# A first hand-synchronised version of the whole DLRM tower: table lookups split between one-hot matmuls and gathers, a symmetric pair product over rotated sums, and the three top layers

A Trainium2 kernel in raw Bass, reviewed for correctness before it was run.

## The reference

~~~python
import numpy as np
import jax
import jax.numpy as jnp
def _softmax(x, axis=-1):
    return jax.nn.softmax(x, axis=axis)
def _gelu(x):
    return jax.nn.gelu(x, approximate=True)
def _silu(x):
    return jax.nn.silu(x)
def _sigmoid(x):
    return jax.nn.sigmoid(x)
def _layernorm(x, axis=-1, eps=1e-05):
    m = jnp.mean(x, axis=axis, keepdims=True)
    v = jnp.var(x, axis=axis, keepdims=True)
    return (x - m) / jnp.sqrt(v + eps)
def _scatter_add(tgt, idx, src, axis=0):
    return tgt.at[idx].add(src)
def _segment_sum(src, seg, n):
    return jax.ops.segment_sum(src, seg, n)
kernel_name = 'mk_dlrm_tower_d1_rec_r8_8b0d45'
def setup_inputs(seed: int=0):
    np.random.seed(seed)
    _w = jnp.asarray
    def _rec_inputs():
        import jax
        import jax.numpy as jnp
        _tk = jax.random.key(seed)
        dense_ctx = jax.random.normal(jax.random.fold_in(_tk, 190), (2048, 16), jnp.float32)
        ids = jnp.stack([jax.random.randint(jax.random.fold_in(_tk, 200 + f), (2048,), 0, v, jnp.int32) for f, v in enumerate([12500, 125000, 1000, 1250, 125000, 1000, 125000, 1000, 1000, 1250, 1250, 12500, 1000, 12500, 1000, 1250, 1250, 1250, 1250, 1000, 1000, 12500, 1000, 1000, 1250, 12500, 12500, 1250, 1000, 1000, 1000, 12500, 1000, 1250, 1250, 1000, 1250, 1000, 1000])], axis=1)
        tbl_0 = 0.05 * jax.random.normal(jax.random.fold_in(_tk, 500 + 0), (12500, 64), jnp.float32)
        tbl_1 = 0.05 * jax.random.normal(jax.random.fold_in(_tk, 500 + 1), (125000, 64), jnp.float32)
        tbl_2 = 0.05 * jax.random.normal(jax.random.fold_in(_tk, 500 + 2), (1000, 64), jnp.float32)
        tbl_3 = 0.05 * jax.random.normal(jax.random.fold_in(_tk, 500 + 3), (1250, 64), jnp.float32)
        tbl_4 = 0.05 * jax.random.normal(jax.random.fold_in(_tk, 500 + 4), (125000, 64), jnp.float32)
        tbl_5 = 0.05 * jax.random.normal(jax.random.fold_in(_tk, 500 + 5), (1000, 64), jnp.float32)
        tbl_6 = 0.05 * jax.random.normal(jax.random.fold_in(_tk, 500 + 6), (125000, 64), jnp.float32)
        tbl_7 = 0.05 * jax.random.normal(jax.random.fold_in(_tk, 500 + 7), (1000, 64), jnp.float32)
        tbl_8 = 0.05 * jax.random.normal(jax.random.fold_in(_tk, 500 + 8), (1000, 64), jnp.float32)
        tbl_9 = 0.05 * jax.random.normal(jax.random.fold_in(_tk, 500 + 9), (1250, 64), jnp.float32)
        tbl_10 = 0.05 * jax.random.normal(jax.random.fold_in(_tk, 500 + 10), (1250, 64), jnp.float32)
        tbl_11 = 0.05 * jax.random.normal(jax.random.fold_in(_tk, 500 + 11), (12500, 64), jnp.float32)
        tbl_12 = 0.05 * jax.random.normal(jax.random.fold_in(_tk, 500 + 12), (1000, 64), jnp.float32)
        tbl_13 = 0.05 * jax.random.normal(jax.random.fold_in(_tk, 500 + 13), (12500, 64), jnp.float32)
        tbl_14 = 0.05 * jax.random.normal(jax.random.fold_in(_tk, 500 + 14), (1000, 64), jnp.float32)
        tbl_15 = 0.05 * jax.random.normal(jax.random.fold_in(_tk, 500 + 15), (1250, 64), jnp.float32)
        tbl_16 = 0.05 * jax.random.normal(jax.random.fold_in(_tk, 500 + 16), (1250, 64), jnp.float32)
        tbl_17 = 0.05 * jax.random.normal(jax.random.fold_in(_tk, 500 + 17), (1250, 64), jnp.float32)
        tbl_18 = 0.05 * jax.random.normal(jax.random.fold_in(_tk, 500 + 18), (1250, 64), jnp.float32)
        tbl_19 = 0.05 * jax.random.normal(jax.random.fold_in(_tk, 500 + 19), (1000, 64), jnp.float32)
        tbl_20 = 0.05 * jax.random.normal(jax.random.fold_in(_tk, 500 + 20), (1000, 64), jnp.float32)
        tbl_21 = 0.05 * jax.random.normal(jax.random.fold_in(_tk, 500 + 21), (12500, 64), jnp.float32)
        tbl_22 = 0.05 * jax.random.normal(jax.random.fold_in(_tk, 500 + 22), (1000, 64), jnp.float32)
        tbl_23 = 0.05 * jax.random.normal(jax.random.fold_in(_tk, 500 + 23), (1000, 64), jnp.float32)
        tbl_24 = 0.05 * jax.random.normal(jax.random.fold_in(_tk, 500 + 24), (1250, 64), jnp.float32)
        tbl_25 = 0.05 * jax.random.normal(jax.random.fold_in(_tk, 500 + 25), (12500, 64), jnp.float32)
        tbl_26 = 0.05 * jax.random.normal(jax.random.fold_in(_tk, 500 + 26), (12500, 64), jnp.float32)
        tbl_27 = 0.05 * jax.random.normal(jax.random.fold_in(_tk, 500 + 27), (1250, 64), jnp.float32)
        tbl_28 = 0.05 * jax.random.normal(jax.random.fold_in(_tk, 500 + 28), (1000, 64), jnp.float32)
        tbl_29 = 0.05 * jax.random.normal(jax.random.fold_in(_tk, 500 + 29), (1000, 64), jnp.float32)
        tbl_30 = 0.05 * jax.random.normal(jax.random.fold_in(_tk, 500 + 30), (1000, 64), jnp.float32)
        tbl_31 = 0.05 * jax.random.normal(jax.random.fold_in(_tk, 500 + 31), (12500, 64), jnp.float32)
        tbl_32 = 0.05 * jax.random.normal(jax.random.fold_in(_tk, 500 + 32), (1000, 64), jnp.float32)
        tbl_33 = 0.05 * jax.random.normal(jax.random.fold_in(_tk, 500 + 33), (1250, 64), jnp.float32)
        tbl_34 = 0.05 * jax.random.normal(jax.random.fold_in(_tk, 500 + 34), (1250, 64), jnp.float32)
        tbl_35 = 0.05 * jax.random.normal(jax.random.fold_in(_tk, 500 + 35), (1000, 64), jnp.float32)
        tbl_36 = 0.05 * jax.random.normal(jax.random.fold_in(_tk, 500 + 36), (1250, 64), jnp.float32)
        tbl_37 = 0.05 * jax.random.normal(jax.random.fold_in(_tk, 500 + 37), (1000, 64), jnp.float32)
        tbl_38 = 0.05 * jax.random.normal(jax.random.fold_in(_tk, 500 + 38), (1000, 64), jnp.float32)
        _rk = jax.random.fold_in(_tk, 7)
        W_top1 = 0.0606339 * jax.random.normal(jax.random.fold_in(_tk, 801), (272, 512), jnp.float32)
        W_top2 = 0.0441942 * jax.random.normal(jax.random.fold_in(_tk, 802), (512, 256), jnp.float32)
        W_top3 = 0.0625 * jax.random.normal(jax.random.fold_in(_tk, 803), (256, 1), jnp.float32)
        b_top1 = jnp.zeros((512,), jnp.float32)
        b_top2 = jnp.zeros((256,), jnp.float32)
        return (dense_ctx, ids, tbl_0, tbl_1, tbl_2, tbl_3, tbl_4, tbl_5, tbl_6, tbl_7, tbl_8, tbl_9, tbl_10, tbl_11, tbl_12, tbl_13, tbl_14, tbl_15, tbl_16, tbl_17, tbl_18, tbl_19, tbl_20, tbl_21, tbl_22, tbl_23, tbl_24, tbl_25, tbl_26, tbl_27, tbl_28, tbl_29, tbl_30, tbl_31, tbl_32, tbl_33, tbl_34, tbl_35, tbl_36, tbl_37, tbl_38, W_top1, b_top1, W_top2, b_top2, W_top3)
    dense_ctx, ids, tbl_0, tbl_1, tbl_2, tbl_3, tbl_4, tbl_5, tbl_6, tbl_7, tbl_8, tbl_9, tbl_10, tbl_11, tbl_12, tbl_13, tbl_14, tbl_15, tbl_16, tbl_17, tbl_18, tbl_19, tbl_20, tbl_21, tbl_22, tbl_23, tbl_24, tbl_25, tbl_26, tbl_27, tbl_28, tbl_29, tbl_30, tbl_31, tbl_32, tbl_33, tbl_34, tbl_35, tbl_36, tbl_37, tbl_38, W_top1, b_top1, W_top2, b_top2, W_top3 = _rec_inputs()
    def _L0_rec_setup():
        import jax, jax.numpy as jnp
        import numpy as np
        key = jax.random.key(seed)
        k1, k2 = jax.random.split(key)
        B, F, E, O = (2048, 39, 64, 256)
        inputs = jax.random.normal(k1, (B, F, E), dtype=jnp.float32)
        p_weight = jax.random.normal(k2, (E * E, O), dtype=jnp.float32) * 0.01
        return {'inputs': inputs, 'p_weight': p_weight}
    _L0_rec_all = _L0_rec_setup()
    _L0_rec_in = {k: v for k, v in _L0_rec_all.items() if k in ('p_weight',)}
    del _L0_rec_all
    return {'dense_ctx': dense_ctx, 'ids': ids, 'tbl_0': tbl_0, 'tbl_1': tbl_1, 'tbl_2': tbl_2, 'tbl_3': tbl_3, 'tbl_4': tbl_4, 'tbl_5': tbl_5, 'tbl_6': tbl_6, 'tbl_7': tbl_7, 'tbl_8': tbl_8, 'tbl_9': tbl_9, 'tbl_10': tbl_10, 'tbl_11': tbl_11, 'tbl_12': tbl_12, 'tbl_13': tbl_13, 'tbl_14': tbl_14, 'tbl_15': tbl_15, 'tbl_16': tbl_16, 'tbl_17': tbl_17, 'tbl_18': tbl_18, 'tbl_19': tbl_19, 'tbl_20': tbl_20, 'tbl_21': tbl_21, 'tbl_22': tbl_22, 'tbl_23': tbl_23, 'tbl_24': tbl_24, 'tbl_25': tbl_25, 'tbl_26': tbl_26, 'tbl_27': tbl_27, 'tbl_28': tbl_28, 'tbl_29': tbl_29, 'tbl_30': tbl_30, 'tbl_31': tbl_31, 'tbl_32': tbl_32, 'tbl_33': tbl_33, 'tbl_34': tbl_34, 'tbl_35': tbl_35, 'tbl_36': tbl_36, 'tbl_37': tbl_37, 'tbl_38': tbl_38, 'W_top1': W_top1, 'b_top1': b_top1, 'W_top2': W_top2, 'b_top2': b_top2, 'W_top3': W_top3, 'L0_rec_p_weight': _L0_rec_in['p_weight']}
def reference(dense_ctx, ids, tbl_0, tbl_1, tbl_2, tbl_3, tbl_4, tbl_5, tbl_6, tbl_7, tbl_8, tbl_9, tbl_10, tbl_11, tbl_12, tbl_13, tbl_14, tbl_15, tbl_16, tbl_17, tbl_18, tbl_19, tbl_20, tbl_21, tbl_22, tbl_23, tbl_24, tbl_25, tbl_26, tbl_27, tbl_28, tbl_29, tbl_30, tbl_31, tbl_32, tbl_33, tbl_34, tbl_35, tbl_36, tbl_37, tbl_38, W_top1, b_top1, W_top2, b_top2, W_top3, L0_rec_p_weight):
    import jax
    import jax.numpy as jnp
    def _L0_rec_ref(inputs, p_weight):
        import jax, jax.numpy as jnp
        import numpy as np
        B, F, E = inputs.shape
        f_sigma = jnp.sum(inputs, axis=1)
        p = (f_sigma[:, :, None] * f_sigma[:, None, :]).reshape(B, E * E)
        return p @ p_weight
    e = jnp.stack([tbl_0[ids[:, 0]], tbl_1[ids[:, 1]], tbl_2[ids[:, 2]], tbl_3[ids[:, 3]], tbl_4[ids[:, 4]], tbl_5[ids[:, 5]], tbl_6[ids[:, 6]], tbl_7[ids[:, 7]], tbl_8[ids[:, 8]], tbl_9[ids[:, 9]], tbl_10[ids[:, 10]], tbl_11[ids[:, 11]], tbl_12[ids[:, 12]], tbl_13[ids[:, 13]], tbl_14[ids[:, 14]], tbl_15[ids[:, 15]], tbl_16[ids[:, 16]], tbl_17[ids[:, 17]], tbl_18[ids[:, 18]], tbl_19[ids[:, 19]], tbl_20[ids[:, 20]], tbl_21[ids[:, 21]], tbl_22[ids[:, 22]], tbl_23[ids[:, 23]], tbl_24[ids[:, 24]], tbl_25[ids[:, 25]], tbl_26[ids[:, 26]], tbl_27[ids[:, 27]], tbl_28[ids[:, 28]], tbl_29[ids[:, 29]], tbl_30[ids[:, 30]], tbl_31[ids[:, 31]], tbl_32[ids[:, 32]], tbl_33[ids[:, 33]], tbl_34[ids[:, 34]], tbl_35[ids[:, 35]], tbl_36[ids[:, 36]], tbl_37[ids[:, 37]], tbl_38[ids[:, 38]]], axis=1)
    z = _L0_rec_ref(e, L0_rec_p_weight)
    z = z.reshape(z.shape[0], -1)
    h = jnp.concatenate([z, dense_ctx], axis=1)
    h = jnp.maximum(h @ W_top1 + b_top1, 0.0)
    h = jnp.maximum(h @ W_top2 + b_top2, 0.0)
    y = h @ W_top3
    return y
_drawn_inputs = setup_inputs
def setup_inputs(seed=0):
    import zlib
    import numpy as np
    out = dict(_drawn_inputs(seed))
    spreads = {'b_top1': (0.0, 0.1), 'b_top2': (0.0, 0.1)}
    factors = {}
    for name, (base, spread) in spreads.items():
        noise = np.random.default_rng([zlib.crc32(name.encode()), seed]).standard_normal(out[name].shape)
        drawn = base * np.exp(spread * noise) if base else spread * noise
        out[name] = jnp.asarray(drawn.astype(out[name].dtype))
    for name, factor in factors.items():
        out[name] = (out[name] * factor).astype(out[name].dtype)
    return out
~~~

## The kernel

A first version; none has passed the check yet.

The kernel sums 39 embedding rows per sample. Twenty small tables stay in SBUF as three bf16 parts and are read by one-hot matmuls on TensorE, while the other nineteen are gathered by indirect DMA. The outer product of the sum with itself is folded by symmetry: each unordered pair (i, j) is formed once from rotated transposes, against the combined weight W[i,j] + W[j,i] built from `wa` and `wb`. The top layers then run feature-major on chunks of 512 samples, with every engine in its own instruction stream and all ordering done by counting semaphores.

~~~python
import concourse.bass as bass
from concourse import mybir
from contextlib import ExitStack
BATCH = 2048
EMB = 64
OUTER = 256
HID1 = 512
HID2 = 256
DENSE = 16
P = 128
TILES = BATCH // P
CHUNK_TILES = 4
CHUNKS = TILES // CHUNK_TILES
CB = CHUNK_TILES * P
ROWS_P = 125
SMALL_J, MID_J = 8, 10
N_SMALL, N_MID = 16, 4
N_HOT = N_SMALL + N_MID
KT_CHUNK = N_SMALL * SMALL_J + N_MID * MID_J
PARTS = 3
SLOTS = MID_J
AHEAD = SMALL_J
STAGES = 4
ROTS = EMB // 2
PAIR_TILES = ROTS // 2 + 1
TURN = ROTS // 2
PRODS = 3
def split_tables(rows):
    small = [f for f, r in enumerate(rows) if r == SMALL_J * ROWS_P][:N_SMALL]
    mid = [f for f, r in enumerate(rows) if r == MID_J * ROWS_P][:N_MID]
    hot = small + mid
    return hot, [f for f in range(len(rows)) if f not in hot]
def pair_pieces(d0):
    cut = [0] + ([TURN] if d0 == 0 else []) + [EMB - d0 - TURN + 1]
    out = [(a, b - a, [(0, TURN, 0)]) for a, b in zip(cut, cut[1:])]
    for i in range(cut[-1], min(EMB, EMB - d0)):
        n = EMB - d0 - i
        out.append((i, 1, [(0, n, 0), (n, TURN - n, EMB)]))
    if d0:
        out.append((EMB - d0, d0, [(0, TURN, EMB)]))
    return out
PIECES = {TURN: pair_pieces(TURN), 0: pair_pieces(0)}
def tower(nc, dense_ctx, ids, tables, w1, b1, w2, b2, w3, w_pair, eye, row_of, out):
    fp32, bf16, fp16, i32 = mybir.dt.float32, mybir.dt.bfloat16, mybir.dt.float16, mybir.dt.int32
    ALU = mybir.AluOpType
    ACT = mybir.ActivationFunctionType
    AX = mybir.AxisListType
    FIELDS = len(tables)
    hot, cold = split_tables([t.shape[0] for t in tables])
    COLD = len(cold)
    J = [SMALL_J] * N_SMALL + [MID_J] * N_MID
    KT0 = [sum(J[:n]) for n in range(N_HOT)]
    with ExitStack() as ctx:
        def sb(name, shape, dt):
            return ctx.enter_context(nc.sbuf_tensor(name, shape, dt))
        def ps(name, shape):
            return ctx.enter_context(nc.psum_tensor(name, shape, fp32))
        def sem(name):
            return ctx.enter_context(nc.semaphore(name))
        ids_sb = sb("ids_sb", [P, TILES, FIELDS], i32)
        index = sb("index", [P, 2 * CHUNK_TILES, FIELDS], i32)
        ids_hot = sb("ids_hot", [P, CHUNKS * N_HOT + 2, CHUNK_TILES], fp16)
        eye_sb = sb("eye_sb", [P, P], fp32)
        eye_h = sb("eye_h", [P, P], fp16)
        row_sb = sb("row_sb", [P, SMALL_J + MID_J], fp32)
        stage = sb("stage", [P, STAGES, MID_J * EMB], fp32)
        rest = sb("rest", [P, 2, MID_J * EMB], fp32)
        parts = sb("parts", [P, KT_CHUNK, PARTS, EMB], bf16)
        parts_flat = parts[:, :, :, :].rearrange("p k s e -> p (k s e)")
        gathered = sb("gathered", [P, 2 * CHUNK_TILES, COLD, EMB], fp32)
        ids_bc = sb("ids_bc", [P, 2, CB], fp16)
        onehot = sb("onehot", [P, SLOTS, CB], bf16)
        wa = sb("wa", [P, PAIR_TILES, OUTER], fp32)
        late = sb("late", [P, PAIR_TILES * OUTER], fp32)
        wb = late[:, :].rearrange("p (k o) -> p k o", k=PAIR_TILES)
        z_sb = late[:, 0:2 * CB].rearrange("p (m b) -> p m b", m=2)
        h1_sb = late[:, 2 * CB:6 * CB].rearrange("p (m b) -> p m b", m=4)
        h2_sb = late[:, 6 * CB:8 * CB].rearrange("p (m b) -> p m b", m=2)
        w1_sb = sb("w1_sb", [P, OUTER // P, HID1], fp32)
        w1d_sb = sb("w1d_sb", [DENSE, HID1], fp32)
        w2_sb = sb("w2_sb", [P, HID1 // P, HID2], fp32)
        w3_sb = sb("w3_sb", [P, HID2 // P], fp32)
        b1_sb = sb("b1_sb", [P, HID1 // P], fp32)
        b2_sb = sb("b2_sb", [P, HID2 // P], fp32)
        dense_sb = sb("dense_sb", [P, TILES, DENSE], fp32)
        dense_t = sb("dense_t", [DENSE, TILES * P], fp32)
        hot_sum = sb("hot_sum", [P, CHUNK_TILES, EMB], fp32)
        cold_sum = sb("cold_sum", [P, CHUNK_TILES, EMB], fp32)
        s_ext = sb("s_ext", [P, CHUNK_TILES, 3, EMB], fp32)
        s_row = s_ext[:, :, :, :].rearrange("p t c e -> p t (c e)")
        s_rep = sb("s_rep", [P, CB], fp32)
        prod = sb("prod", [P, PRODS, CB], fp32)
        y_sb = sb("y_sb", [P, TILES], fp32)
        acc_ps = ps("acc_ps", [P, 2, 512])
        bc_ps = ps("bc_ps", [P, 2, 512])
        rot_ps = ps("rot_ps", [P, 2, 512])
        z_ps = ps("z_ps", [P, 2, 512])
        ids_landed = sem("ids_landed")
        index_landed = [sem(f"index_landed{i}") for i in range(2 * CHUNK_TILES)]
        const_landed = sem("const_landed")
        table_landed = [sem(f"table_landed{i}") for i in range(STAGES)]
        weight_landed = sem("weight_landed")
        pair_w_landed = sem("pair_w_landed")
        tile_landed = [sem(f"tile_landed{i}") for i in range(2 * CHUNK_TILES)]
        out_landed = sem("out_landed")
        ids_hot_ready = sem("ids_hot_ready")
        eye_h_ready = sem("eye_h_ready")
        hi_ready = sem("hi_ready")
        rest_ready = sem("rest_ready")
        mid_ready = sem("mid_ready")
        lo_ready = sem("lo_ready")
        dense_tr = sem("dense_tr")
        dense_ready = sem("dense_ready")
        bc_done = sem("bc_done")
        bc_copied = sem("bc_copied")
        hot_ready = sem("hot_ready")
        hot_free = sem("hot_free")
        wb_cleared = sem("wb_cleared")
        pair_w_ready = sem("pair_w_ready")
        hot_summed = sem("hot_summed")
        slot_free = sem("slot_free")
        s_ready = sem("s_ready")
        rep_done = sem("rep_done")
        rep_copied = sem("rep_copied")
        rot_done = sem("rot_done")
        prod_ready = sem("prod_ready")
        prod_used = sem("prod_used")
        z_copied = sem("z_copied")
        h1_done = sem("h1_done")
        h1_ready = sem("h1_ready")
        h2_done = sem("h2_done")
        h2_ready = sem("h2_ready")
        y_done = sem("y_done")
        y_copied = sem("y_copied")
        PAIR_LOADS = 2 * (1 + sum(len(runs) for d in PIECES for _, _, runs in PIECES[d]))
        COPIES = [[CHUNK_TILES * EMB, P], [0, 3], [1, EMB]]
        block = ctx.enter_context(nc.Block())
        @block.sync
        def _(sp):
            ids_t = ids.rearrange("(p t) f -> p t f", p=P)
            for u in range(2):
                sp.dma_start(index[:, u, :], ids_t[:, u, :]).then_inc(index_landed[u], 16)
            sp.dma_start(ids_sb[:, :, :], ids.rearrange("(p t) f -> p t f", p=P)).then_inc(ids_landed, 16)
            sp.dma_start(eye_sb[:, :], eye).then_inc(const_landed, 16)
            sp.dma_start(row_sb[:, :], row_of).then_inc(const_landed, 16)
            sp.dma_start(dense_sb[:, :, :], dense_ctx.rearrange("(p t) f -> p t f", p=P)).then_inc(const_landed, 16)
            for u in range(2, 2 * CHUNK_TILES):
                sp.dma_start(index[:, u, :], ids_t[:, u, :]).then_inc(index_landed[u], 16)
            for n, f in enumerate(hot):
                if n >= STAGES:
                    sp.wait_ge(lo_ready, n - STAGES + 1)
                sp.dma_start(stage[0:ROWS_P, n % STAGES, 0:J[n] * EMB],
                             tables[f].rearrange("(p j) e -> p (j e)", j=J[n])).then_inc(table_landed[n % STAGES], 16)
            sp.wait_ge(wb_cleared, 1)
            def load_pairs(at, i, n, d, k, n_k, wrap):
                j = i + d + k - wrap
                for dst, base, step_i, step_k in ((wa, EMB * i + j, EMB + 1, 1), (wb, EMB * j + i, EMB + 1, EMB)):
                    src = bass.AP(w_pair.tensor, base * OUTER, [[step_i * OUTER, n], [step_k * OUTER, n_k], [1, OUTER]])
                    if dst is wb and d == 0 and k == 0:
                        if n_k > 1:
                            src = bass.AP(w_pair.tensor, (base + EMB) * OUTER,
                                          [[step_i * OUTER, n], [step_k * OUTER, n_k - 1], [1, OUTER]])
                            sp.dma_start(dst[at:at + n, 1:n_k, :], src).then_inc(pair_w_landed, 16)
                    else:
                        sp.dma_start(dst[at:at + n, k:k + n_k, :], src).then_inc(pair_w_landed, 16)
            for at0, d in ((0, TURN), (EMB, 0)):
                for i, n, runs in PIECES[d]:
                    at = at0 + (i - (TURN if at0 else 0)) % EMB
                    for k, n_k, wrap in runs:
                        load_pairs(at, i, n, d, k, n_k, wrap)
            load_pairs(0, 0, ROTS, TURN, TURN, 1, 0)
            with sp.Fori(1, CHUNKS // 2) as pair:
                for u in range(2 * CHUNK_TILES):
                    sp.wait_ge(tile_landed[u], pair * (16 * COLD))
                    sp.dma_start(index[:, u, :], ids_t[:, bass.ds(pair * (2 * CHUNK_TILES) + u, 1), :]
                                 .rearrange("p t f -> p (t f)")).then_inc(index_landed[u], 16)
            sp.wait_ge(y_copied, CHUNKS)
            sp.dma_start(out.rearrange("(p t) o -> p (t o)", p=P), y_sb[:, :]).then_inc(out_landed, 16)
            sp.wait_ge(out_landed, 16)
        @block.gpsimd
        def _(pool):
            with pool.Fori(0, CHUNKS // 2) as pair:
                for u in range(2 * CHUNK_TILES):
                    pool.wait_ge(index_landed[u], (pair + 1) * 16)
                    pool.wait_ge(slot_free, pair * (2 * CHUNK_TILES) + u + 1)
                    nc.gpsimd.nop()
                    for g, f in enumerate(cold):
                        nc.gpsimd.indirect_dma_start(
                            out=gathered[:, u, g, :], out_offset=None, in_=tables[f],
                            in_offset=bass.IndirectOffsetOnAxis(ap=index[:, u, f:f + 1], axis=0),
                        ).then_inc(tile_landed[u], 16)
        @block.scalar
        def _(act):
            act.dma_start(w1_sb[:, :, :], w1[0:OUTER, :].rearrange("(k p) m -> p k m", p=P)).then_inc(weight_landed, 16)
            act.dma_start(w1d_sb[:, :], w1[OUTER:OUTER + DENSE, :]).then_inc(weight_landed, 16)
            act.dma_start(w2_sb[:, :, :], w2.rearrange("(k p) m -> p k m", p=P)).then_inc(weight_landed, 16)
            with nc.allow_non_contiguous_dma(reason="a few hundred single elements"):
                act.dma_start(w3_sb[:, :], w3.rearrange("(k p) o -> p (k o)", p=P)).then_inc(weight_landed, 16)
                act.dma_start(b1_sb[:, :], b1.rearrange("(k p) -> p k", p=P)).then_inc(weight_landed, 16)
                act.dma_start(b2_sb[:, :], b2.rearrange("(k p) -> p k", p=P)).then_inc(weight_landed, 16)
            def high(n):
                act.wait_ge(table_landed[n % STAGES], 16 * (n // STAGES + 1))
                nc.scalar.activation(
                    parts[0:ROWS_P, KT0[n]:KT0[n] + J[n], 0, :],
                    stage[0:ROWS_P, n % STAGES, 0:J[n] * EMB].rearrange("p (j e) -> p j e", e=EMB),
                    ACT.Copy).then_inc(hi_ready, 1)
            def middle(n):
                act.wait_ge(rest_ready, n + 1)
                nc.scalar.activation(
                    parts[0:ROWS_P, KT0[n]:KT0[n] + J[n], 1, :],
                    rest[0:ROWS_P, n % 2, 0:J[n] * EMB].rearrange("p (j e) -> p j e", e=EMB),
                    ACT.Copy).then_inc(mid_ready, 1)
            high(0)
            for n in range(N_HOT):
                if n + 1 < N_HOT:
                    high(n + 1)
                middle(n)
            for c in range(CHUNKS):
                act.wait_ge(dense_tr, c + 1)
                nc.scalar.activation(dense_t[:, c * CB:(c + 1) * CB], bc_ps[0:DENSE, c % 2, :], ACT.Copy)\
                    .then_inc(dense_ready, 1)
            def copy_ids(table, h, built):
                act.wait_ge(bc_done, table + 1)
                if built is not None:
                    act.wait_ge(hot_ready, built)
                nc.scalar.activation(ids_bc[:, h, :], bc_ps[:, h, :], ACT.Copy).then_inc(bc_copied, 1)
            copy_ids(0, 0, None)
            copy_ids(1, 1, None)
            act.wait_ge(weight_landed, 16 * 6)
            with act.Fori(0, CHUNKS) as c:
                with act.Fori(0, N_SMALL // 2) as m:
                    for h in range(2):
                        copy_ids(c * N_HOT + m * 2 + (h + 2), h, c * KT_CHUNK + m * (2 * SMALL_J) + (h + 1) * SMALL_J)
                with act.Fori(0, N_MID // 2) as m:
                    for h in range(2):
                        copy_ids(c * N_HOT + m * 2 + (N_SMALL + h + 2), h,
                                 c * KT_CHUNK + m * (2 * MID_J) + (N_SMALL * SMALL_J + (h + 1) * MID_J))
                act.wait_ge(rep_done, c + 1)
                act.wait_ge(prod_ready, c * PAIR_TILES)
                nc.scalar.activation(s_rep[0:EMB, :], rot_ps[0:EMB, 1, :], ACT.Copy)
                act.wait_ge(rot_done, c * PAIR_TILES + 1)
                nc.scalar.activation(s_rep[EMB:P, :], rot_ps[EMB:P, 0, :], ACT.Copy).then_inc(rep_copied, 1)
                act.wait_ge(prod_used, c * PAIR_TILES + (PAIR_TILES + PRODS))
                for m in range(2):
                    nc.scalar.activation(z_sb[:, m, :], z_ps[:, m, :], ACT.Copy).then_inc(z_copied, 1)
                for m in range(4):
                    act.wait_ge(h1_done, 4 * c + m + 1)
                    src = rot_ps[:, m, :] if m < 2 else z_ps[:, m - 2, :]
                    nc.scalar.activation(h1_sb[:, m, :], src, ACT.Relu, bias=b1_sb[:, m:m + 1]).then_inc(h1_ready, 1)
                for m in range(2):
                    act.wait_ge(h2_done, 2 * c + m + 1)
                    nc.scalar.activation(h2_sb[:, m, :], rot_ps[:, m, :], ACT.Relu, bias=b2_sb[:, m:m + 1])\
                        .then_inc(h2_ready, 1)
                act.wait_ge(y_done, c + 1)
                nc.scalar.activation(y_sb[:, bass.ds(c * CHUNK_TILES, CHUNK_TILES)], z_ps[:, 0, 0:CHUNK_TILES],
                                     ACT.Copy).then_inc(y_copied, 1)
        @block.vector
        def _(dve):
            dve.sem_inc(slot_free, 2 * CHUNK_TILES)
            nc.vector.memset(ids_hot[:, CHUNKS * N_HOT:, :], 0.0)
            nc.vector.memset(wb[EMB:P, 0, :], 0.0).then_inc(wb_cleared, 1)
            dve.wait_ge(ids_landed, 16)
            for n, f in enumerate(hot):
                last = nc.vector.tensor_copy(
                    ids_hot[:, 0:CHUNKS * N_HOT, :].rearrange("p (c n) t -> p c n t", n=N_HOT)[:, :, n, :],
                    ids_sb[:, :, f].rearrange("p (c t) -> p c t", t=CHUNK_TILES))
            last.then_inc(ids_hot_ready, 1)
            dve.wait_ge(const_landed, 16 * 3)
            nc.vector.tensor_copy(eye_h[:, :], eye_sb[:, :]).then_inc(eye_h_ready, 1)
            for n in range(N_HOT):
                j, st, r = J[n], stage[0:ROWS_P, n % STAGES, 0:J[n] * EMB], rest[0:ROWS_P, n % 2, 0:J[n] * EMB]
                st = st.rearrange("p (j e) -> p j e", e=EMB)
                r = r.rearrange("p (j e) -> p j e", e=EMB)
                dve.wait_ge(hi_ready, n + 1)
                nc.vector.tensor_tensor(r, st, parts[0:ROWS_P, KT0[n]:KT0[n] + j, 0, :], ALU.subtract)\
                    .then_inc(rest_ready, 1)
                dve.wait_ge(rest_ready, n + 1)
                dve.wait_ge(mid_ready, n + 1)
                nc.vector.tensor_tensor(parts[0:ROWS_P, KT0[n]:KT0[n] + j, 2, :], r,
                                        parts[0:ROWS_P, KT0[n]:KT0[n] + j, 1, :], ALU.subtract).then_inc(lo_ready, 1)
            def build(table, tile, h, j_count, row0):
                dve.wait_ge(bc_copied, table + 1)
                for j in range(j_count):
                    dve.wait_ge(hot_free, tile + j + 1)
                    nc.vector.tensor_scalar(onehot[0:ROWS_P, j, :], ids_bc[0:ROWS_P, h, :],
                                            row_sb[0:ROWS_P, row0 + j:row0 + j + 1], None,
                                            ALU.is_equal).then_inc(hot_ready, 1)
            with dve.Fori(0, CHUNKS // 2) as pair:
                for q in range(2):
                    c = pair * 2 + q
                    with dve.Fori(0, N_SMALL // 2) as m:
                        for h in range(2):
                            build(c * N_HOT + m * 2 + h, c * KT_CHUNK + m * (2 * SMALL_J) + h * SMALL_J, h, SMALL_J, 0)
                    with dve.Fori(0, N_MID // 2) as m:
                        for h in range(2):
                            build(c * N_HOT + N_SMALL + m * 2 + h,
                                  c * KT_CHUNK + N_SMALL * SMALL_J + m * (2 * MID_J) + h * MID_J, h, MID_J, SMALL_J)
                    if q == 0:
                        with dve.If(pair < 1):
                            dve.wait_ge(pair_w_landed, 16 * PAIR_LOADS)
                            nc.vector.tensor_tensor(wa[:, 0:PAIR_TILES - 1, :], wa[:, 0:PAIR_TILES - 1, :],
                                                    wb[:, 0:PAIR_TILES - 1, :], ALU.add)
                            nc.vector.tensor_tensor(wa[0:ROTS, PAIR_TILES - 1, :], wa[0:ROTS, PAIR_TILES - 1, :],
                                                    wb[0:ROTS, PAIR_TILES - 1, :], ALU.add).then_inc(pair_w_ready, 1)
                    dve.wait_ge(hot_free, (c + 1) * KT_CHUNK + AHEAD)
                    for b in range(2):
                        last = nc.vector.tensor_reduce(
                            hot_sum[:, 2 * b:2 * b + 2, :],
                            acc_ps[:, b, 0:2 * PARTS * EMB].rearrange("p (t s e) -> p t e s", t=2, s=PARTS), AX.X, ALU.add)
                    last.then_inc(hot_summed, 1)
                    for u in range(CHUNK_TILES):
                        slot = q * CHUNK_TILES + u
                        dve.wait_ge(tile_landed[slot], (pair + 1) * (16 * COLD))
                        nc.vector.tensor_reduce(cold_sum[:, u, :], gathered[:, slot, :, :].rearrange("p g e -> p e g"),
                                                AX.X, ALU.add).then_inc(slot_free, 1)
                        dve.wait_ge(slot_free, c * CHUNK_TILES + (2 * CHUNK_TILES + u + 1))
                        dve.wait_ge(hot_summed, c + 1)
                        nc.vector.tensor_tensor(s_ext[:, u, :, :], bass.AP(cold_sum, u * EMB, COPIES),
                                                bass.AP(hot_sum, u * EMB, COPIES), ALU.add).then_inc(s_ready, 1)
                    dve.wait_ge(rep_copied, c + 1)
                    for k in range(PAIR_TILES):
                        rows = P if k < PAIR_TILES - 1 else ROTS
                        dve.wait_ge(rot_done, c * PAIR_TILES + k + 1)
                        dve.wait_ge(prod_used, c * PAIR_TILES + k + 1)
                        nc.vector.tensor_tensor(prod[0:rows, k % PRODS, :], rot_ps[0:rows, k % 2, :],
                                                s_rep[0:rows, :], ALU.mult).then_inc(prod_ready, 1)
        @block.tensor
        def _(pe):
            pe.sem_inc(hot_free, AHEAD)
            pe.sem_inc(prod_used, PRODS)
            pe.wait_ge(const_landed, 16 * 3)
            for c in range(CHUNKS):
                if c >= 2:
                    pe.wait_ge(dense_ready, c - 1)
                for u in range(CHUNK_TILES):
                    last = nc.tensor.transpose(bc_ps[0:DENSE, c % 2, u * P:(u + 1) * P],
                                               dense_sb[:, c * CHUNK_TILES + u, :], eye_sb[:, :])
                last.then_inc(dense_tr, 1)
            pe.wait_ge(dense_ready, CHUNKS)
            pe.wait_ge(ids_hot_ready, 1)
            pe.wait_ge(eye_h_ready, 1)
            def spread(table, h):
                for u in range(CHUNK_TILES):
                    idx = ids_hot[:, :, :].rearrange("p n t -> p (n t)")[:, bass.ds(table * CHUNK_TILES + u, 1)]
                    last = nc.tensor.matmul(bc_ps[:, h, u * P:(u + 1) * P], idx.to_broadcast([P, P]), eye_h[:, :],
                                            start=True, stop=True)
                last.then_inc(bc_done, 1)
            spread(0, 0)
            spread(1, 1)
            pe.wait_ge(lo_ready, N_HOT)
            def look_up(tile, kt, j_count, first):
                for j in range(j_count):
                    pe.wait_ge(hot_ready, tile + j + 1)
                    for u in range(CHUNK_TILES):
                        at = (u % 2) * PARTS * EMB
                        last = nc.tensor.matmul(
                            acc_ps[:, u // 2, at:at + PARTS * EMB], onehot[0:ROWS_P, j, u * P:(u + 1) * P],
                            parts_flat[0:ROWS_P, bass.ds((kt + j) * (PARTS * EMB), PARTS * EMB)],
                            start=first and j == 0 and u % 2 == 0, stop=False, skip_group_check=True)
                    last.then_inc(hot_free, 1)
            with pe.Fori(0, CHUNKS) as c:
                pe.wait_ge(s_ready, c * CHUNK_TILES)
                for h in range(2):
                    pe.wait_ge(bc_copied, c * N_HOT + h + 1)
                    spread(c * N_HOT + h + 2, h)
                    look_up(c * KT_CHUNK + h * SMALL_J, h * SMALL_J, SMALL_J, h == 0)
                with pe.Fori(1, N_SMALL // 2) as m:
                    for h in range(2):
                        pe.wait_ge(bc_copied, c * N_HOT + m * 2 + h + 1)
                        spread(c * N_HOT + m * 2 + h + 2, h)
                        look_up(c * KT_CHUNK + m * (2 * SMALL_J) + h * SMALL_J, m * (2 * SMALL_J) + h * SMALL_J, SMALL_J, False)
                with pe.Fori(0, N_MID // 2) as m:
                    for h in range(2):
                        pe.wait_ge(bc_copied, c * N_HOT + N_SMALL + m * 2 + h + 1)
                        spread(c * N_HOT + N_SMALL + m * 2 + h + 2, h)
                        kt = N_SMALL * SMALL_J + m * (2 * MID_J) + h * MID_J
                        look_up(c * KT_CHUNK + kt, kt, MID_J, False)
                def rotate(bank, turn, rows, signal):
                    for u in range(CHUNK_TILES):
                        last = nc.tensor.transpose(rot_ps[0:rows, bank, u * P:(u + 1) * P],
                                                   s_row[:, u, turn:turn + rows], eye_sb[:, :])
                    last.then_inc(signal, 1)
                def rotate_tile(k):
                    rotate(k % 2, TURN + k, P if k < PAIR_TILES - 1 else ROTS, rot_done)
                pe.wait_ge(s_ready, (c + 1) * CHUNK_TILES)
                pe.wait_ge(h2_ready, 2 * c)
                rotate(1, 0, P, rep_done)
                rotate_tile(0)
                pe.wait_ge(rep_copied, c + 1)
                rotate_tile(1)
                pe.wait_ge(y_copied, c)
                pe.wait_ge(pair_w_ready, 1)
                for k in range(PAIR_TILES):
                    rows = P if k < PAIR_TILES - 1 else ROTS
                    pe.wait_ge(prod_ready, c * PAIR_TILES + k + 1)
                    for m in range(2):
                        last = nc.tensor.matmul(z_ps[:, m, :], wa[0:rows, k, m * P:(m + 1) * P],
                                                prod[0:rows, k % PRODS, :], start=k == 0, stop=k == PAIR_TILES - 1)
                    last.then_inc(prod_used, 1)
                    if k + 2 < PAIR_TILES:
                        rotate_tile(k + 2)
                for m in range(4):
                    dst = rot_ps[:, m, :] if m < 2 else z_ps[:, m - 2, :]
                    nc.tensor.matmul(dst, w1d_sb[:, m * P:(m + 1) * P], dense_t[:, bass.ds(c * CB, CB)],
                                     start=True, stop=False)
                    for k in range(2):
                        pe.wait_ge(z_copied, 2 * c + 2)
                        last = nc.tensor.matmul(dst, w1_sb[:, k, m * P:(m + 1) * P], z_sb[:, k, :],
                                                start=False, stop=k == 1)
                    last.then_inc(h1_done, 1)
                for m in range(2):
                    for k in range(4):
                        pe.wait_ge(h1_ready, 4 * c + k + 1)
                        last = nc.tensor.matmul(rot_ps[:, m, :], w2_sb[:, k, m * P:(m + 1) * P], h1_sb[:, k, :],
                                                start=k == 0, stop=k == 3)
                    last.then_inc(h2_done, 1)
                pe.wait_ge(h2_ready, 2 * c + 2)
                for u in range(CHUNK_TILES):
                    for k in range(2):
                        last = nc.tensor.matmul(z_ps[:, 0, u:u + 1], h2_sb[:, k, u * P:(u + 1) * P], w3_sb[:, k:k + 1],
                                                start=k == 0, stop=k == 1)
                last.then_inc(y_done, 1)
_FIELDS = 39
_TABLES = [f"tbl_{f}" for f in range(_FIELDS)]
_INS = ["dense_ctx", "ids"] + _TABLES + ["W_top1", "b_top1", "W_top2", "b_top2", "W_top3", "L0_rec_p_weight"]
def kernel(**inputs):
    import numpy as np
    import concourse.bacc as bacc
    from concourse.bass_utils import run_bass_kernel_spmd
    arrays = {f"in_{name}": np.ascontiguousarray(inputs[name]) for name in _INS}
    arrays["in_eye"] = np.eye(P, dtype=np.float32)
    lane = np.arange(P)[:, None]
    arrays["in_row_of"] = np.concatenate(
        [lane * j + np.arange(j)[None, :] for j in (SMALL_J, MID_J)], axis=1).astype(np.float32)
    nc = bacc.Bacc("TRN2", target_bir_lowering=False, num_devices=1)
    ap = {name: nc.dram_tensor(name, a.shape, mybir.dt.from_np(a.dtype), kind="ExternalInput").ap()
          for name, a in arrays.items()}
    y = nc.dram_tensor("y", (BATCH, 1), mybir.dt.float32, kind="ExternalOutput").ap()
    tower(nc, ap["in_dense_ctx"], ap["in_ids"], [ap[f"in_{t}"] for t in _TABLES], ap["in_W_top1"], ap["in_b_top1"],
          ap["in_W_top2"], ap["in_b_top2"], ap["in_W_top3"], ap["in_L0_rec_p_weight"], ap["in_eye"], ap["in_row_of"], y)
    return run_bass_kernel_spmd(nc, [arrays], core_ids=[0]).results[0]["y"]
~~~

## The check

The check is the build for the chip, then a run in the instruction-level simulator with its race detector on. The run must end, and the outputs must be finite and agree with the reference within bounds. The ways it can end:

A. it passes
B. a data race: two accesses to the same memory (SBUF, PSUM or DRAM) that nothing orders, a PSUM bank conflict among them
C. a semaphore race: a wait that different increments can meet, or an increment or clear that is not ordered with a wait and can change what the wait sees
D. deadlock or hang: instructions wait on each other for ever, whether the build finds the cycle, the simulator stops, or the run times out
E. NaN or inf turns up in an output or on the way
F. wrong values: finite, but they differ from the reference by more than the check allows
G. a read of memory that was never written or still holds another tile's data, or an access out of bounds
H. the build refuses the kernel: no space, an operand or instruction that the hardware rules do not allow, or a check of the builder such as low-precision accumulation
I. the chip stops the program with an error

## The review, before the run

**Pair weights (least trusted).** `load_pairs` normally issues two DMAs per run, one into `wa` and one into `wb`, each with `.then_inc(pair_w_landed, 16)`. The consumer is VectorE in chunk 0: `dve.wait_ge(pair_w_landed, 16 * PAIR_LOADS)`, where `PAIR_LOADS = 2 * (1 + sum(len(runs) ...))`.

- `pair_pieces(16)`: cut is [0, 33]. One piece of one run, i = 33..47 with two runs each, and a tail of one run: 1 + 30 + 1 = 32.
- `pair_pieces(0)`: cut is [0, 16, 49]. Two pieces of one run, and i = 49..63 with two runs each: 2 + 30 = 32.
- `PAIR_LOADS` = 2 * (1 + 64) = 130, so the wait is for 2080.

The diagonal branch `if dst is wb and d == 0 and k == 0:` drops column 0 and issues its DMA only `if n_k > 1`. At i = 63, d = 0, the runs are `(0, 1, 0)` and `(1, 15, 64)`. The first has k = 0 and n_k = 1, so its `wb` load is skipped altogether.

All other diagonal runs have n_k of 2 or more. The extra `load_pairs(0, 0, ROTS, TURN, TURN, 1, 0)` has d = 16 and issues both loads. That gives 129 DMAs, and the semaphore ends at 2064. Nothing else increments `pair_w_landed`.

The `If(pair < 1)` body is entered on the first trip, so VectorE waits for ever. TensorE then stops at `pe.wait_ge(s_ready, (c + 1) * CHUNK_TILES)`, ScalarE at `rep_done`, GpSimd at `slot_free` for pair 1, and SP at `y_copied`.

**Pair layout.** Rows 0..63 hold i = r, j = i + 16 + k. Rows 64..127 hold i = (r' + 16) % 64, j = i + k, matching `s_rep` and `rotate_tile`. Tile 16 covers distance 32 once, on 32 rows. The skipped diagonal is zeroed by `memset(wb[EMB:P, 0, :], 0.0)`. Data coverage is complete; only the count is wrong.

**One-hot ring.** `hot_free` starts at 8, so building tile t needs tile t-8 consumed. Ten slots cover the change from 8 to 10 tiles per table in both directions. Safe.

**Ids broadcast.** `spread(T+2)` waits for `bc_copied` T+1, and `copy_ids(T+2)` waits for all of T's `hot_ready`. Tables 80 and 81 read the two zeroed extra entries. Safe.

**Table split.** `stage` is reloaded only after `lo_ready`. VectorE waits on its own `rest_ready` before reading `rest`, which the Trainium skill's VectorE page requires for a same-engine read after write. Safe.

**Gathers.** There are 19 cold tables, and the waits at 304 and 608 match. Index slots are reloaded only after 304, and `slot_free` starts at 8. Safe.

**PSUM.** The four tensors fill exactly eight banks. In `acc_ps` only even u of the first tile sets `start`. The odd neighbour finds its bits cleared and overwrites, the shared-bank idiom on the Trainium skill's PSUM page. `rot_ps` and `z_ps` reuse is covered by `prod_ready`, `rep_copied`, `z_copied`, `h1_ready`, `h2_ready` and `y_copied`.

**`prod` slots.** The index is k % 3 and 17 is not a multiple of 3, so at a chunk change `prod_used` alone leaves slot 0 uncovered. `dve.wait_ge(rep_copied, c + 1)` orders it, because `rep_done` follows all of the previous chunk's z matmuls.

**`late` aliasing.** `z_sb`, `h1_sb` and `h2_sb` overwrite `wb` only after `prod_used`, which follows the `wa + wb` add. Safe.

**Weights.** TensorE never waits on `weight_landed`, but ScalarE does so before its first `rep_copied`, which TensorE waits for. Safe.

**Space and numerics.** SBUF use is about 204,000 bytes per partition against about 213,000 usable. Ids below 1250 are exact in fp16, and three bf16 parts carry nearly all of fp32. No unwritten read was found.

Chances: A 2%, B 2%, C 1%, D 90%, E 0.5%, F 1%, G 1%, H 2%, I 0.5%.

Forecast: D.

## The result

The version deadlocked.

~~~text
DeadlockException: Deadlock detected!
simulate(): machine quiescent with 7 timeline(s) still parked — deadlock:
  core 0 I-1329: parked on SemWait { wait: SyncWait { sync_type: semaphore, id: 115, ant_name: Some("pair_w_landed"), wait_mode: sem_ge_imm, wait_value: Some(2080), wait_reg: None }, receive_overhead_ns: 7 }
  core 0 I-1330: parked on DeviceAcquire { device: Engine { engine: DVE, component: WAIT_STAGE }, role: OTHER, parts: DeviceParts { mask: 65535, mode: 0 } }
  core 0 I-1331: parked on DeviceAcquire { device: Engine { engine: DVE, component: WAIT_STAGE }, role: OTHER, parts: DeviceParts { mask: 65535, mode: 0 } }
  core 0 I-254: parked on SemWait { wait: SyncWait { sync_type: semaphore, id: 153, ant_name: Some("y_copied"), wait_mode: sem_ge_imm, wait_value: Some(4), wait_reg: None }, receive_overhead_ns: 0 }
  core 0 I-2718: parked on SemWait { wait: SyncWait { sync_type: semaphore, id: 141, ant_name: Some("s_ready"), wait_mode: sem_ge_reg, wait_value: None, wait_reg: Some("PE_tmp_2714") }, receive_overhead_ns: 12 }
  core 0 I-275: parked on SemWait { wait: SyncWait { sync_type: semaphore, id: 140, ant_name: Some("slot_free"), wait_mode: sem_ge_reg, wait_value: None, wait_reg: Some("Pool_tmp_270") }, receive_overhead_ns: 8 }
  core 0 I-943: parked on SemWait { wait: SyncWait { sync_type: semaphore, id: 142, ant_name: Some("rep_done"), wait_mode: sem_ge_reg, wait_value: None, wait_reg: Some("Activation_tmp_939") }, receive_overhead_ns: 4 }
  The program has branches, so an instruction said to be still to come may never run.
  Core 0: DVE is stuck at I-1329 (TensorTensor, kernel.py:301): pair_w_landed (Sem115) is 2064 and must be >= 2080. Everything found on this core that adds to it has run; SP I-229 (DMACopy, kernel.py:165) is the last in program order.
  Core 0: SP is stuck at I-254 (DMACopy, kernel.py:178): y_copied (Sem153) is 0 and must be >= 4. ACT I-988 (Activation, kernel.py:255) would add 1, but comes 20 instructions after I-943, where ACT is stuck.
  Core 0: PE is stuck at I-2718 (RegisterAlu, just before kernel.py:380): s_ready (Sem141) is 0 and must be >= 4. DVE I-1356 (TensorTensor, kernel.py:318) would add 1, but comes 10 instructions after I-1329, where DVE is stuck; 7 more instructions would add to it.
  Core 0: ACT is stuck at I-943 (RegisterAlu, just before kernel.py:240): rep_done (Sem142) is 0 and must be >= 1. PE I-2723 (Matmult, kernel.py:380) would add 1, but comes 4 instructions after I-2718, where PE is stuck.
[cut]
~~~

## The repair

A later version passed the same check. Against the failing version:

~~~diff
--- before.py
+++ after.py
@@ -102,6 +102,7 @@
         weight_landed = sem("weight_landed")
         pair_w_landed = sem("pair_w_landed")
         tile_landed = [sem(f"tile_landed{i}") for i in range(2 * CHUNK_TILES)]
+        tiles_begun = sem("tiles_begun")
         out_landed = sem("out_landed")
         ids_hot_ready = sem("ids_hot_ready")
         eye_h_ready = sem("eye_h_ready")
@@ -132,7 +133,7 @@
         h2_ready = sem("h2_ready")
         y_done = sem("y_done")
         y_copied = sem("y_copied")
-        PAIR_LOADS = 2 * (1 + sum(len(runs) for d in PIECES for _, _, runs in PIECES[d]))
+        PAIR_LOADS = 2 * (1 + sum(len(runs) for d in PIECES for _, _, runs in PIECES[d])) - 1
         COPIES = [[CHUNK_TILES * EMB, P], [0, 3], [1, EMB]]
         block = ctx.enter_context(nc.Block())
         @block.sync
@@ -183,7 +184,7 @@
                 for u in range(2 * CHUNK_TILES):
                     pool.wait_ge(index_landed[u], (pair + 1) * 16)
                     pool.wait_ge(slot_free, pair * (2 * CHUNK_TILES) + u + 1)
-                    nc.gpsimd.nop()
+                    pool.sem_inc(tiles_begun, 1)
                     for g, f in enumerate(cold):
                         nc.gpsimd.indirect_dma_start(
                             out=gathered[:, u, g, :], out_offset=None, in_=tables[f],
~~~

## Which parts matter

Each of these was run through the same check:

- only the part of the repair at lines 105 to 105 (from `out_landed = sem("out_landed")`) of the failing version: deadlocked, as before
- only the part of the repair at lines 135 to 135 (from `PAIR_LOADS = 2 * (1 + sum(len(runs) for d in PIECES for _, _, runs in `) of the failing version: passed the check

## Why

The fault is one DMA that is counted but never issued. The wait total is written as `PAIR_LOADS = 2 * (1 + sum(len(runs) for d in PIECES for _, _, runs in PIECES[d]))`, two loads for every run. VectorE waits for that total with `dve.wait_ge(pair_w_landed, 16 * PAIR_LOADS)`.

**What is counted.** `pair_pieces(16)` gives one piece of one run, fifteen pieces of two runs (i = 33..47) and a tail of one run, which is 32. `pair_pieces(0)` gives two pieces of one run and fifteen pieces of two runs (i = 49..63), which is also 32. The separate call `load_pairs(0, 0, ROTS, TURN, TURN, 1, 0)` is the added 1. So `PAIR_LOADS` is 2 * 65 = 130 and the wait is for 2080.

**What is issued.** For the diagonal, the branch `if dst is wb and d == 0 and k == 0:` drops column 0, which `memset(wb[EMB:P, 0, :], 0.0)` has already cleared. It issues the remaining columns only under `if n_k > 1:`. At i = 63 the first run is `(0, 1, 0)`, so its only column is the diagonal and nothing is loaded. Every other diagonal run that starts at k = 0 has at least two columns. That leaves 129 DMAs, and 129 * 16 = 2064.

The tool prints these numbers: `pair_w_landed (Sem115) is 2064 and must be >= 2080`. It adds that everything it found that increments the semaphore has run. So there is no cycle at the root. VectorE waits for an increment that no instruction will make.

**How the others stop.** The `q == 0` block under `dve.If(pair < 1)` stands in VectorE's code before the cold sums, which increment `slot_free`, and the adds into `s_ext`, which increment `s_ready`.

- TensorE finishes the look-ups of its first chunk, then waits for `s_ready` to reach 4. VectorE's increments come after its stuck wait.
- ScalarE waits for `rep_done`, which TensorE raises in `rotate(1, 0, P, rep_done)`, after its `s_ready` wait.
- SP has issued its last index loads and waits for `y_copied` to reach 4. ScalarE raises it after its `rep_done` wait.
- GpSimd is parked on `slot_free`. VectorE's initial 8 covers all eight waits of the first trip, so this is the second trip's first wait, for 9.

**The repair.** The `- 1` on the `PAIR_LOADS` line removes the fault. The run of that part alone passed, with `nc.gpsimd.nop()` still in place. It cures the fault and does not only silence the check. 2064 is the sum of all 129 full increments, so the wait still cannot be met before every load has landed. The skipped load needs no replacement, because its destination is the zeroed diagonal.

The other two changes have nothing to do with the deadlock. Declaring `tiles_begun` alone deadlocked as before. The swap of the nop for `pool.sem_inc(tiles_begun, 1)` was not run by itself, but the count fix passes without it. No line of the diff waits on `tiles_begun`, and what it is for is not settled by the evidence.

## On a chip

Yes: the wait asks for more than the program ever adds, so on a chip VectorE would also stop there and the run would end in a timeout. This rests on the count in the code and on the Trainium skill's page on debugging hangs, which names unsatisfiable semaphore waits as a usual cause of a kernel hang; no run on a chip is shown.

## The review in hindsight

The forecast was right in letter, place and numbers. The deciding step was to evaluate `PAIR_LOADS` and the loop that issues the loads separately, and not to take the formula as a description of the loop. Listing the runs of `pair_pieces(0)` to the end brought out i = 63, where `n_k` is 1 and the branch `if n_k > 1:` issues nothing. From there 130 against 129, and 2080 against 2064, followed.

The review also checked that nothing else increments `pair_w_landed`, and that the `If(pair < 1)` body is entered on the first trip. Its list of where TensorE, ScalarE, GpSimd and SP would then stop matches the tool's message. Its separation of data from count, "Data coverage is complete; only the count is wrong", is borne out by the run in which the count alone was changed and the check passed. One side remark is off, without bearing on the outcome. The `prod` note names slot 0 only; slot 1, last used by k = 16, is left uncovered by `prod_used` too, and the same `rep_copied` wait orders it.

## What to carry to other kernels

When a semaphore total comes from a formula and the increments come from a loop with branches, count both sides separately with real numbers. Look first at the edge cases where a branch issues nothing, such as a run of length one whose only element is skipped. Where the total must mean that every DMA has landed, the wait has to equal the sum of the full increments: one load too many in the formula hangs the kernel.
